# A change to a kernel

A Trainium2 kernel in raw Bass. Each change is traced through the code before it is run; then its result is given, and at the end why.

## The inputs

From the reference program:

~~~python
kernel_name = 'mk_gnn_preln_d1_gnn_r16_8da1f6'
~~~

The reference program's inputs, by name, type and shape:

~~~text
x: float32 [6250, 64]
src: int32 [206250]
dst: int32 [206250]
edge_attr_64: float32 [206250, 64]
L0_gnn_enc_node_w: float32 [64, 64]
L0_gnn_enc_node_b: float32 [64]
L0_gnn_enc_edge_w: float32 [64, 64]
L0_gnn_enc_edge_b: float32 [64]
L0_gnn_ln_g: float32 [4, 64]
L0_gnn_ln_b: float32 [4, 64]
L0_gnn_mlp1_w: float32 [4, 64, 128]
L0_gnn_mlp1_b: float32 [4, 128]
L0_gnn_mlp_ln_g: float32 [4, 128]
L0_gnn_mlp_ln_b: float32 [4, 128]
L0_gnn_mlp2_w: float32 [4, 128, 64]
L0_gnn_mlp2_b: float32 [4, 64]
L0_gnn_t: float32 [4]
~~~

## The kernel

This version passes the check below. Parts that the changes do not touch are left out, as marked.

~~~python
from contextlib import ExitStack
import numpy as np
import concourse.bass as bass
from concourse import mybir
from concourse.alu_op_type import AluOpType as ALU
FP32 = mybir.dt.float32
BF16 = mybir.dt.bfloat16
I32 = mybir.dt.int32
ACT = mybir.ActivationFunctionType
AX = mybir.AxisListType
EPS_MSG = 1e-07
# ... lines 12 to 21 stand in the diff
        self.mid = edges // 2
        self.b_tile = (self.mid - 64) // 128
# ... lines 24 to 31 left out
        assert self.ns_lo >= 128 * (self.pairs - 1) and self.ns_hi + self.NP < nodes + 128
        self.RP = 2 * self.NP + 128
# ... lines 34 to 45 stand in the diff
        self.SP = max(self.S)
        self.voff = [sum(self.V[:d]) for d in range(self.ND + 1)]
        self.units = [(0,)] + [(d, d + 1) for d in range(1, self.ND, 2)]
        self.where = {d: (u, i) for u, ds in enumerate(self.units) for i, d in enumerate(ds)}
        self.RT = self.NN + 1
        self.TC = -(--(-edges // 128) // 127)
        self.CH = 128 * self.TC
# ... lines 53 to 58 stand in the diff
               ("b", 128), ("g1", 1), ("bb1", 1), ("t", 1), ("flip", 1), ("move", 1)):
    PACK[_n] = (_at, _at + _w)
    _at += _w
PACK_COLS = _at
# ... lines 63 to 69 stand in the diff
    _at += _w
CONST_COLS = _at
KEEP_COLS = CONST["wn"][0]
class Count:
    def __init__(self, sem):
        self.sem, self.n = sem, 0
    def __call__(self, ins, by=1):
        ins.then_inc(self.sem, by)
        self.n += by
        return self.n
class Landed:
    def __init__(self, sem):
        self.sem, self.n = sem, 0
    def __call__(self, ins):
        ins.then_inc(self.sem, 16)
        self.n += 16
        return self.sem, self.n
def scratch(nc, S, T):
    def dram(name, shape, dt=FP32):
        T[name] = nc.dram_tensor(name, shape, dt, kind="Internal").ap()
    dram("tbl", [2 * S.RP, 64])
    dram("slotd", [128 * S.CH, 1], I32)
    dram("ovd", [128 * S.CH, 1])
    dram("srt", [S.NN, 4])
# ... lines 94 to 100 stand in the diff
    ND, G = S.ND, S.G
    top = ExitStack()
    def sb(name, shape, dt=FP32, ctx=None):
        return (ctx or top).enter_context(nc.sbuf_tensor(name, shape, dt))
    with top:
        sems = [top.enter_context(nc.semaphore(f"m{i}")) for i in range(56)]
        assert [s.num for s in sems] == list(range(sems[0].num, sems[0].num + len(sems)))
        names = iter(sems)
        pe_s, ve_s, ae_s = (next(names) for _ in range(3))
        ld_s = [next(names) for _ in range(8)]
        st_s = [next(names) for _ in range(8)]
        pk_s, io_s, x_s, e_s, o_s = (next(names) for _ in range(5))
        gq_s = [next(names) for _ in range(16)]
        def fresh():
            return Count(pe_s), Count(ve_s), Count(ae_s)
        def clear_all():
            nc.all_engine_barrier()
            GP.dma_reset(range(gq_s[0].num, gq_s[-1].num + 1))
            GP.sem_clear(range(sems[0].num, sems[-1].num + 1))
            nc.all_engine_barrier()
        def vwait(value):
            VE.wait_ge(ve_s, value)
        def awaits(engine, *tokens):
            for token in tokens:
                engine.wait_ge(*token)
        bank = [top.enter_context(nc.psum_tensor(f"bank{i}", [128, 512], FP32)) for i in range(8)]
# ... lines 127 to 129 left out
        ident, iota, be, prow, base, full, iota1, we = (
# ... lines 131 to 133 left out
        zpw = sb("zpw", [128, ND, 96])
        zp = zpw[:, :, :].bitcast(BF16)
        srt = sb("srt_t", [128, ND, 4])
# ... lines 137 to 169 left out
        def straight(steps):
            while True:
                try:
                    next(steps)
                except StopIteration as e:
                    return e.value
# ... lines 176 to 194 left out
        def encode_edges(P, A, ctx, begin):
            ea = sb("ea_in", [128, 4, 1024], FP32, ctx)
            es = sb("es_out", [128, 4, 1024], FP32, ctx)
            ea_l = [Landed(s) for s in st_s[0:4]]
            es_l = [Landed(s) for s in gq_s[0:4]]
            k_enc, k_ev, ea_at, es_at = {}, {}, {}, {}
            def load(b):
                if b >= 4:
                    SP.wait_ge(pe_s, k_enc[b - 4])
                ea_at[b] = ea_l[b % 4](SP.dma_start(
                    ea[:, b % 4, :], T["ea2"][:, 1024 * b:1024 * b + 1024]))
            for b in range(3):
                load(b)
            yield
            for b in range(S.SB):
                if b + 3 < S.SB:
                    load(b + 3)
                awaits(PE, ea_at[b])
                if b >= 2:
                    PE.wait_ge(ae_s, k_ev[b - 2])
                else:
                    awaits(PE, *begin())
                for q in range(8):
                    k = PE.matmul(
                        bank[2 * (b % 2) + q // 4][:, 128 * (q % 4):128 * (q % 4) + 128],
                        ea[:, b % 4, 128 * q:128 * q + 128], we, start=True, stop=True)
                k_enc[b] = P(k)
                AE.wait_ge(pe_s, k_enc[b])
                if b >= 4:
                    awaits(AE, es_at[b - 4])
                for q in (0, 1):
                    k_ev[b] = A(AE.copy(es[:, b % 4, 512 * q:512 * q + 512],
                                        bank[2 * (b % 2) + q][:, :]))
                AE.wait_ge(ae_s, k_ev[b])
                es_at[b] = es_l[b % 4](AE.dma_start(
                    T["enc"][2048 * b:2048 * b + 2048, :].rearrange("(p t) f -> p (t f)", t=16),
                    es[:, b % 4, :]))
                yield
            return [es_at[b] for b in range(S.SB - 4, S.SB)]
        def prepare():
            P, V, A = fresh()
            W = S.CH + 128
            with ExitStack() as pc:
# ... lines 238 to 260 stand in the diff
                sq = sb("sq", [128, 2, 512], FP32, pc)
                n2 = 2 * S.pairs
                mu = sb("mu", [128, 4, n2], FP32, pc)
                mui = sb("mui", [128, n2], I32, pc)
                one = sb("one", [128, 128], FP32, pc)
# ... lines 266 to 270 left out
                ni = sb("ni", [128, 3, ND], I32, pc)
# ... lines 272 to 274 left out
                tmp = sb("tmp", [128, ND], FP32, pc)
# ... lines 276 to 278 left out
                ov_l, srt_l = Landed(gq_s[10]), Landed(gq_s[11])
                z_l, w_l = Landed(st_s[5]), Landed(st_s[6])
# ... lines 281 to 284 left out
                got_s = s_l(SP.dma_start(sc[:, :], bass.AP(T["sl2"].tensor, 0,
                                                           [[S.CH, 128], [1, W]])))
                c_l(AE.dma_start(cst[:, :], T["cst"][:, KEEP_COLS:CONST_COLS]))
                got_c = c_l(AE.dma_start(keep[:, :], T["cst"][:, 0:KEEP_COLS]))
# ... lines 289 to 294 stand in the diff
                for _ in range(24):
                    PE.matmul(bank[7][:, 0:128], one[:, :], one[:, :], start=True, stop=True)
                awaits(PE, got_c, got_x)
                groups = [(g, min(4, S.pairs - g)) for g in range(0, S.pairs, 4)]
                k_q, k_v, k_p, k_m = {}, {}, {}, {}
                def variances(i):
                    g, n = groups[i]
                    PE.wait_ge(ae_s, k_q[i])
# ... lines 303 to 315 left out
                for i, (g, n) in enumerate(groups):
                    c0, w = 128 * g, 128 * n
                    if i >= 2:
                        PE.wait_ge(ae_s, k_q[i - 2])
# ... lines 320 to 323 left out
                    AE.wait_ge(pe_s, k)
                    if i >= 2:
                        AE.wait_ge(pe_s, k_v[i - 2])
# ... lines 327 to 333 stand in the diff
                awaits(VE, got_m, got_c)
                k_junk = {}
# ... lines 336 to 344 left out
                GP.wait_ge(ve_s, k)
                row_at, k_row = {}, {}
                def fetch_rows(d):
                    if d >= 4:
                        GP.wait_ge(ve_s, k_row[d - 4])
# ... lines 350 to 352 left out
                def count_rows():
# ... lines 354 to 357 left out
                    for d in range(ND):
                        awaits(VE, row_at[d])
# ... lines 360 to 370 left out
                awaits(VE, got_s, got_d)
# ... lines 372 to 384 left out
                N = S.CH + 64
# ... lines 386 to 407 left out
                k_rp = V(VE.scalar_tensor_tensor(rp, cf, 512.0, rl, ALU.mult, ALU.add))
                PE.wait_ge(ve_s, k_rp)
# ... lines 410 to 415 stand in the diff
                k = V(VE.tensor_reduce(ext[:, :], same[:, :], AX.X, ALU.min))
                vwait(k)
                V(VE.tensor_scalar(bad[:, 0:1], ext[:, :], 0.0, None, ALU.is_lt))
# ... lines 419 to 423 left out
                k = V(VE.tensor_scalar(sh[:, 0:N], sh[:, 0:N], 2, None, ALU.logical_shift_right))
                vwait(k)
                k_eight = V(VE.tensor_copy(eight, sh[:, 0:N]))
# ... lines 427 to 433 stand in the diff
                                                ALU.mult, ALU.add))
                    vwait(k)
                    k = V(VE.scalar_tensor_tensor(eq[:, 1, :], run[:, 0:N], 1.0, eq[:, 0, :],
                                                  ALU.is_equal, ALU.mult))
                    vwait(k)
# ... lines 439 to 445 stand in the diff
                vwait(k)
                k = V(VE.tensor_tensor(cell[:, 64:W], cell[:, 64:W], eight, ALU.add))
                k = V(VE.tensor_tensor_scan(run[:, 0:N], same[:, :], dup[:, :], 0.0,
# ... lines 449 to 455 stand in the diff
                k = V(VE.tensor_tensor(same[:, :], same[:, :], dup[:, :], ALU.mult))
                vwait(k)
# ... lines 458 to 461 left out
                k = V(VE.scalar_tensor_tensor(sh[:, 0:S.CH], sc[:, 128:W], 128.0,
                                              same[:, 64:N], ALU.mult, ALU.add))
# ... lines 464 to 482 stand in the diff
                k = straight(rsqrt_steps(V, mu[:, 0, :], mu[:, 1, :], mu[:, 2, :], mu[:, 3, :],
                                         mui[:, :], k))
                vwait(k)
                for i, (g, n) in enumerate(groups):
                    encode(i)
                    VE.wait_ge(pe_s, k_p[i])
# ... lines 489 to 493 left out
                vwait(k_m[len(groups) - 1])
                k_zo = V(VE.tensor_tensor(zo[:, :, :], zs[:, :, :], nb[:, None, :].broadcast_to(
                    [128, S.pairs, 128]), ALU.add))
                k_zz = V(VE.tensor_tensor(zs[:, :, :], zs[:, :, :], c["bn"][:, None, :]
                                          .broadcast_to([128, S.pairs, 128]), ALU.add))
# ... lines 499 to 505 left out
                for lo in (0, S.RT):
                    z_at = z_l(SP.dma_start(T["ztab"][lo:lo + 1, :], zrow[:, :]))
                vwait(k_zo)
                for j0, s in ((0, 0), (1, 1)):
                    n, at = S.pairs - j0, S.pairs * s
# ... lines 511 to 520 left out
                for lo in (1, S.RT + 1):
                    z_at = z_l(SP.dma_start(T["ztab"][lo:lo + S.NN, 64:160].rearrange(
                        "(b p) c -> p b c", p=128), zpw[:, :, :]))
                vwait(k_deg)
                V(VE.tensor_copy(oneb[:, :], one[:, :]))
                V(VE.tensor_copy(lowb[:, :], c["lower"]))
                NB = 64 * ND
                flat = key[:, :, :].rearrange("p a b -> p (a b)")[:, 0:NB]
# ... lines 529 to 538 stand in the diff
                vwait(k)
                k = V(VE.tensor_tensor(ov, ov, tmp[:, :], ALU.mult))
# ... lines 541 to 545 left out
                for i, a in enumerate(range(0, NB, 512)):
                    w = min(512, NB - a)
                    if i >= 2:
                        PE.wait_ge(ae_s, k_b[i - 2])
# ... lines 550 to 554 left out
                    AE.wait_ge(pe_s, k)
                    k_b[i] = A(AE.copy(before[:, a:a + w], bank[4 + i % 2][:, 0:w]))
                    VE.wait_ge(pe_s, k)
# ... lines 558 to 564 left out
                VE.wait_ge(ae_s, k_b[len(k_b) - 1])
# ... lines 566 to 575 left out
                GP.wait_ge(ve_s, k)
# ... lines 577 to 580 left out
                awaits(SP, srt_at)
                got_r = r_l(SP.dma_start(srt[:, :, :], T["srt"].rearrange("(d p) c -> p d c",
                                                                          p=128)))
                awaits(VE, got_r, got_t)
# ... lines 585 to 599 left out
                VE.wait_ge(pe_s, k)
                k = V(VE.tensor_reduce(tot[:, 0:1], bank[4][:, 0:5], AX.X, ALU.add))
                vwait(k)
# ... lines 603 to 609 stand in the diff
            with ExitStack() as fc:
                z = sb("z", [128, S.pairs, 128], FP32, fc)
                npd = sb("npd", [128, ND], FP32, fc)
                wri = sb("wri", [128, ND], I32, fc)
                dci = sb("dci", [128, ND], I32, fc)
                outi = sb("outi", [128, ND], I32, fc)
                ovi = sb("ovi", [128, S.voff[-1]], I32, fc)
# ... lines 617 to 619 left out
                VE.memset(h[:, :, :], 0.0).then_inc(e_s, 1)
                VE.wait_ge(e_s, 1)
                VE.sem_clear(e_s)
# ... lines 623 to 633 left out
                with nc.Fori(0, S.L - 1) as i:
                    layer(i, "mid", layer_args)
# ... lines 636 to 642 stand in the diff
            assert max(KP) <= 128 and max(MP) <= 128
            rpi = sb("rpi", [128, ND], I32, yc)
            cmb = sb("cmb", [128, 2, 2, 64], I32, yc)
# ... lines 646 to 649 left out
            edge = sb("edge", [128, 2, 64 * max(KP + MP)], FP32, yc)
# ... lines 651 to 654 left out
            code = sb("code", [128, 2, 128], FP32, yc)
            lct = sb("lct", [128, S.first], BF16, yc)
            lcf = sb("lcf", [128, G - S.first], FP32, yc)
            cbf = sb("cbf", [128, 2, 512], FP32, yc)
            idb = sb("idb", [128, 128], BF16, yc)
            cb = sb("cb", [128, 4, 512], BF16, yc)
# ... lines 661 to 666 stand in the diff
            V(VE.tensor_tensor(npd[:, :], full, srt[:, :, 1], ALU.subtract))
# ... lines 668 to 677 stand in the diff
            def fetch(u):
                for i, d in enumerate(units[u]):
                    if u >= 2:
                        GP.wait_ge(ve_s, k["kc"][u - 2])
# ... lines 682 to 684 left out
                if u >= 2:
                    awaits(GP, at["cell"][u - 2])
# ... lines 687 to 694 left out
            def fill(work, to, *waits):
                m = n_fill[0]
                n_fill[0] += 1
                if m >= 4:
                    PE.wait_ge(ae_s, k["ev"][m - 4])
                q, src = work(bank[4 + m % 4])
                q = P(q)
                AE.wait_ge(pe_s, q)
# ... lines 703 to 706 left out
            def turn_codes(u):
                kk, n = K[u], M[u]
                awaits(VE, at["cmb"][u])
                for i, d in enumerate(units[u]):
# ... lines 711 to 717 left out
                    if u:
                        VE.wait_ge(pe_s, k["turned"])
# ... lines 720 to 733 left out
            def turn_edges(u):
                awaits(PE, at["edge"][u])
# ... lines 736 to 746 left out
            def spread(u):
                kp, mp = KP[u], MP[u]
                VE.wait_ge(ae_s, k["kct"][u])
                for a in range(0, 128, 7):
# ... lines 751 to 753 left out
                    if g >= 3:
                        VE.wait_ge(pe_s, k["put"][g - 3])
# ... lines 756 to 760 left out
                    if a == 0:
                        PE.wait_ge(ae_s, k["byk"])
# ... lines 763 to 772 left out
            def turn_back(u):
                mp = MP[u]
                PE.wait_ge(ae_s, k["bys"])
# ... lines 776 to 791 left out
                SP.wait_ge(ae_s, q)
                for i, d in enumerate(units[u]):
                    a = 64 * M[u] * i
# ... lines 795 to 848 stand in the diff
                elif wide == 2:
                    to = to.rearrange("p (a t i) -> p a t i", t=2, i=128)
                    for t in (0, 1):
                        q = V(VE.tensor_scalar(
                            to[:, :, t, :], wave.rearrange("p (a i) -> p a i", i=128),
                            prow[:, t:t + 1], None, ALU.is_equal))
                else:
                    for j in range(len(four)):
                        q = V(VE.tensor_tensor(
                            to[:, 1024 * j:1024 * j + 1024].rearrange("p (t i) -> p t i", i=128),
# ... lines 859 to 864 stand in the diff
                    for steps in list(two):
                        try:
                            next(steps)
# ... lines 868 to 885 stand in the diff
                        both.append(turn_edges(u + 1))
# ... lines 887 to 898 stand in the diff
            (z, h, npd, wri, dci, outi, ovi, xb, gb, mx, top_x, cm, ds, nt, zb, zr) = args
            final = tag == "last"
            P, V, A = fresh()
            lc = ExitStack()
            with lc:
# ... lines 904 to 906 left out
                oh = sb("oh_" + tag, [128, 2, 128 * S.ones[-1]], BF16, lc)
                xg = zr if final else None
                gps = bank[0:4]
                both, NA, NB = bank[4:6], bank[6], bank[7]
# ... lines 911 to 919 left out
                at = {n: {} for n in ("x", "oh", "g", "xg")}
# ... lines 921 to 938 left out
                def load_oh(d):
                    if d >= 2:
                        SP.wait_ge(pe_s, k["pass"][d - 2])
# ... lines 942 to 944 left out
                def gathers(d):
                    if d >= 2:
                        GP.wait_ge(ve_s, k["over"][d - 2])
# ... lines 948 to 952 left out
                def passes(d, j):
                    if j == 0:
                        awaits(PE, at["oh"][d])
# ... lines 956 to 971 left out
                def add(d, j):
                    if j == 0:
                        awaits(VE, at["x"][d])
                    VE.wait_ge(pe_s, k["pass"][d, j])
                    lo, hi = 8 * j, min(G, 8 * j + 8)
                    x = x_of(d, lo, hi)
                    k["add"][d] = V(VE.tensor_tensor(x, gps[j % n_gp][:, 0:64 * (hi - lo)], x,
                                                     ALU.add))
# ... lines 980 to 982 left out
                def over(d):
                    awaits(VE, at["g"][d], at["x"][d])
                    x = x_of(d, G, S.S[d])
                    k["over"][d] = V(VE.tensor_tensor(x, gb[d % 2][:, 0:64 * S.V[d]], x, ALU.add))
                def most(d):
                    n, src = S.S[d], xb[d % 2]
                    q = max(k["over"][d], k["add"][d])
                    if d >= 2:
                        VE.wait_ge(ae_s, k["cm"][d - 2])
# ... lines 992 to 1007 left out
                def sub(d, i):
# ... lines 1009 to 1011 left out
                    if n >= n_ep:
                        VE.wait_ge(pe_s, k["sums"][ring_user[n - n_ep]])
# ... lines 1014 to 1023 left out
                def mul(d, i):
                    a, b = slices(d)[i]
                    r = ring(d, i)
                    VE.wait_ge(ae_s, k["exp"][d, i])
# ... lines 1028 to 1041 left out
                def fold(d):
                    u, i = S.where[d]
                    VE.wait_ge(pe_s, k["sums"][d, len(slices(d)) - 1])
# ... lines 1045 to 1051 left out
                def node_unit(u):
# ... lines 1053 to 1151 left out
                    parts = zb[:, r, :, 64:160].bitcast(BF16)
# ... lines 1153 to 1167 left out
                now = {"unit": None, "part": None}
                def steps(n, last):
                    for _ in range(n):
                        if now["unit"] and now["part"] != last:
                            part = next(now["unit"], "end")
# ... lines 1173 to 1192 left out
                row0 = (S.L - 1) % 2 * S.RT + 1 if final else (number % 2) * S.RT + 1
# ... lines 1194 to 1251 left out
        def general_layers(gs):
            NP, NT = S.NP, S.NT
# ... lines 1254 to 1263 left out
            we, wn, bn, cen, ms = (gcst[:, slice(*CONST[n])] for n in ("we", "wn", "bn", "cen",
# ... lines 1265 to 1274 left out
            P, V, A = fresh()
            with ExitStack() as pc:
# ... lines 1277 to 1283 left out
                zo = sb("gzo", [128, 4, 128], FP32, pc)
# ... lines 1285 to 1367 left out
            def node_pair(j, cnt, row0, n_io):
                P, V, A = cnt
# ... lines 1370 to 1448 left out
            def general():
                with ExitStack() as gc:
# ... lines 1451 to 1469 left out
                    def one_tile(sweep, s, t):
                        P, V, A = fresh()
# ... lines 1472 to 1506 left out
                        def col(tile, i):
# ... lines 1508 to 1532 left out
            last = S.pairs - 1
            out_parts = [(0, 1)] + ([(1, last)] if last > 1 else []) + [(last, last + 1)]
            ov = h[:, :, :].rearrange("p j (s f) -> p j s f", s=2)
# ... lines 1536 to 1551 left out
            with nc.Fori(0, S.L) as number:
                SP.dma_start(pack[:, :], T["pack"][bass.ds(number, 1), :, :].rearrange(
                    "a p c -> (a p) c")).then_inc(pk_s, 16)
                row0 = ((number + 1) % 2) * S.RP
                nodes = {}
                P, V, A = fresh()
# ... lines 1558 to 1578 left out
def lay_out(S, a):
    N, E, NP, NT = S.N, S.E, S.NP, S.NT
# ... lines 1581 to 1621 left out
    part = np.arange(128, dtype=f32)[:, None]
# ... lines 1623 to 1652 left out
def kernel(**inputs):
# ... lines 1654 to 1656 left out
    S = Shapes(a["x"].shape[0], a["src"].shape[0], a["L0_gnn_t"].shape[0])
    laid = lay_out(S, a)
    nc = bacc.Bacc("TRN2", target_bir_lowering=False, num_devices=1)
    T = {k: nc.dram_tensor("in_" + k, list(v.shape), mybir.dt.from_np(v.dtype),
                           kind="ExternalInput").ap() for k, v in laid.items()}
    T["out"] = nc.dram_tensor("out_0", [S.front + S.NN, 64], FP32, kind="ExternalOutput").ap()
# ... lines 1663 to 1666 left out
~~~

## The check

Each version is built for the chip and then run in the instruction-level simulator with its race detector on. The run must end, and the outputs must be finite and agree with the reference within bounds. A version can fail by a data race, a semaphore race, a deadlock, NaN or inf, wrong values, a read of memory that it has not written, or a refusal by the build. The simulator fills memory that was never written with NaN and refuses most reads of bytes that still belong to an earlier tile.

## Change 1, to the kernel above

~~~diff
--- before.py
+++ after.py
@@ -12,10 +12,11 @@
 LN_EPS = 1e-05
 NEG = -3.0e38
 RSQRT_SEED = 0x5F3759DF
-OVER = (35, 20, 18, 17, 17, 16, 15, 15, 14, 14, 13, 13, 13, 12, 12, 12, 12, 11, 11, 11, 11, 10,
-        10, 10, 10, 10, 9, 9, 9, 9, 8, 8, 8, 8, 8, 7, 7, 7, 7, 6, 6, 6, 6, 5, 5, 5, 4, 4, 3)
+OVER = (39, 22, 20, 19, 18, 18, 17, 16, 16, 16, 15, 15, 15, 14, 14, 14, 13, 13, 13, 13, 12, 12, 12,
+        12, 11, 11, 11, 11, 11, 10, 10, 10, 10, 9, 9, 9, 9, 8, 8, 8, 8, 7, 7, 7, 6, 6, 5, 5, 4)
 OH_PARTS = 8
-EDGES = (64,) + (56,) * 6 + (48,) * 18 + (45,) * 5 + (42,) * 19
+EDGES = (64,) + (54,) * 2 + (50,) * 2 + (48,) * 4 + (46,) * 8 + (44,) * 8 + (42,) * 8 + (40,) * 16
+SCATTERED = 16
 class Shapes:
     def __init__(self, nodes, edges, layers):
         self.N, self.E, self.L = nodes, edges, layers
@@ -34,12 +35,12 @@
         self.ND = -(-nodes // 128)
         self.NN = 128 * self.ND
         assert self.ND == len(OVER) == len(EDGES) == 2 * self.pairs - 1
-        self.first = 1 + self.ND // 2
+        self.first, self.eight = 1 + self.ND // 2, 3
         self.groups = [(0, 1)] + [(b, 2) for b in range(1, self.ND, 2)]
-        self.groups += [(b, 8) for b in range(1, self.ND, 8)]
+        self.groups += [(b, 8) for b in range(8 * self.eight - 7, self.ND, 8)]
         self.G = len(self.groups)
         self.ones = [sum(n for _, n in self.groups[:s]) for s in range(self.G + 1)]
-        assert self.ND % 8 == 1 and self.G == 31
+        assert self.ND % 8 == 1 and self.G == 29
         self.V = OVER
         self.K = EDGES
         self.S = [self.G + v for v in self.V]
@@ -53,6 +54,8 @@
         self.NC = -(-edges // 512)
         self.SB = -(-(edges + 64) // 2048)
         self.at = [128 * sum(self.S[:d]) for d in range(self.ND + 1)]
+        self.put = list(range(self.ND - SCATTERED, self.ND))
+        assert SCATTERED % 2 == 0 and len({self.K[d] for d in self.put}) == 1
 PACK = {}
 _at = 0
 for _n, _w in (("w1", 256), ("w2", 64), ("b1", 256), ("b2", 128), ("g", 128),
@@ -63,7 +66,7 @@
 CONST = {}
 _at = 0
 for _n, _w in (("ident", 128), ("iota", 128), ("be", 128), ("prow", 8),
-               ("base", 31), ("full", 49), ("iota1", 128), ("we", 128), ("wn", 128), ("bn", 128), ("cen", 128),
+               ("base", 29), ("full", 49), ("iota1", 128), ("we", 128), ("wn", 128), ("bn", 128), ("cen", 128),
                ("ms", 2), ("lower", 128), ("shift", 128), ("wrap", 128), ("node", 49),
                ("bins", 64), ("most_v", 49), ("most_k", 49), ("real", 49)):
     CONST[_n] = (_at, _at + _w)
@@ -94,7 +97,7 @@
     dram("zraw", [S.NN, 64])
     dram("ztab", [2 * S.RT, 160])
     dram("enc", [2048 * S.SB, 64])
-    dram("ecell", [S.at[-1], 64])
+    dram("ecell", [S.at[-1] + 128, 64])
     dram("ohd", [S.ND, OH_PARTS, 128, 128 * S.ones[-1] // OH_PARTS], BF16)
 def build(nc, S, T):
     PE, VE, AE, GP, SP = nc.tensor, nc.vector, nc.scalar, nc.gpsimd, nc.sync
@@ -238,23 +241,24 @@
                 cst = sb("cst", [128, CONST_COLS - KEEP_COLS], FP32, pc)
                 c = {n: cst[:, a - KEEP_COLS:b - KEEP_COLS] for n, (a, b) in CONST.items()
                      if a >= KEEP_COLS}
-                dc = sb("dc", [128, W], I32, pc)
-                sc = sb("sc", [128, W], I32, pc)
+                ints = sb("ints", [128, 2, W], I32, pc)
+                floats = sb("floats", [128, 2, W], FP32, pc)
+                dc, sc = ints[:, 0, :], ints[:, 1, :]
+                cell, run = floats[:, 0, :], floats[:, 1, :]
                 sh = sb("sh", [128, W], I32, pc)
-                cell = sb("cell", [128, W], FP32, pc)
                 key = sb("key", [128, 2, W], BF16, pc)
                 eq = sb("eq", [128, 2, S.CH + 64], BF16, pc)
                 dup = sb("dup", [128, S.CH + 64], BF16, pc)
                 same = sb("same", [128, S.CH + 64], FP32, pc)
-                run = sb("run", [128, W], FP32, pc)
                 smp = sb("smp", [128, S.NC], I32, pc)
                 rw = sb("rw", [128, 4, 576], I32, pc)
                 junk = sb("junk", [128, 3, 576], BF16, pc)
+                clr = sb("clr", [128, 64 * S.S[S.put[0]]], FP32, pc)
                 tin = sb("tin", [128, S.L], FP32, pc)
                 xt = sb("xt", [128, S.NP], FP32, pc)
                 zs = sb("zs", [128, S.pairs, 128], FP32, pc)
                 zo = sb("zo", [128, S.pairs, 128], FP32, pc)
-                sh2 = run[:, :].bitcast(I32)
+                sh2 = run.bitcast(I32)
                 eight, win = key[:, 0, 0:S.CH + 64], key[:, 1, 0:S.CH + 64]
                 xr = zo[:, :, :].rearrange("p j c -> p (j c)")
                 rest = sb("rest", [128, S.pairs, 64], FP32, pc)
@@ -289,6 +293,7 @@
                 got_x = x_l(AE.dma_start(xt[:, :], T["xt2"]))
                 got_t = t_l(AE.dma_start(tin[:, :], bass.AP(T["t"].tensor, 0,
                                                             [[0, 128], [1, S.L]])))
+                GP.memset(clr[:, :], 0.0).then_inc(e_s, 1)
                 k_one = V(VE.memset(one[:, :], 1.0))
                 V(VE.memset(zrow[:, :], 0.0))
                 PE.wait_ge(ve_s, k_one)
@@ -327,7 +332,9 @@
                     A(AE.activation(sq[:, i % 2, 0:w], bank[i % 2][:, 0:w], ACT.Square))
                     k_q[i] = A(AE.activation(xr[:, c0:c0 + w], bank[i % 2][:, 0:w], ACT.Relu))
                 variances(len(groups) - 1)
-                encoded = straight(encode_edges(P, A, pc, lambda: [(ae_s, k_q[len(groups) - 1])]))
+                encoding = encode_edges(P, A, pc, lambda: [(ae_s, k_q[len(groups) - 1])])
+                for _ in range(1 + 3 * S.SB // 4):
+                    next(encoding)
                 nodes = c["node"]
                 cf, rl, rp, rend, deg, ov, rank = (nod[:, i, 0:ND] for i in range(7))
                 V(VE.memset(nod[:, 2, ND:ND + 1], float(S.E)))
@@ -410,6 +417,13 @@
                 PE.matmul(bank[4][:, 0:ND], c["shift"], nod[:, 2, 0:ND], start=True, stop=False)
                 k_sh = P(PE.matmul(bank[4][:, 0:ND], c["wrap"], nod[:, 2, 1:ND + 1],
                                    start=False, stop=True))
+                VE.wait_ge(pe_s, k_sh)
+                k_re = V(VE.tensor_copy(rend, bank[4][:, 0:ND]))
+                k_e = V(VE.tensor_scalar(tmp[:, :], bank[4][:, 0:ND], -1.0, 0.0, ALU.add, ALU.max))
+                vwait(k_e)
+                k_oi = V(VE.tensor_copy(ni[:, 1, :], tmp[:, :]))
+                k_deg = V(VE.tensor_tensor(deg, rend, rp, ALU.subtract))
+                encoded = straight(encoding)
                 k_same = V(VE.tensor_tensor(same[:, :], dc[:, 64:W], dc[:, 63:W - 1],
                                             ALU.subtract))
                 vwait(k_same)
@@ -427,7 +441,7 @@
                 k_win = V(VE.memset(win, 0.0))
                 for j in range(S.G - S.first):
                     vwait(max(k_eight, k_win))
-                    k = V(VE.scalar_tensor_tensor(eq[:, 0, :], eight, j + 1.0, dup[:, :],
+                    k = V(VE.scalar_tensor_tensor(eq[:, 0, :], eight, float(S.eight + j), dup[:, :],
                                                   ALU.is_equal, ALU.mult))
                     vwait(max(k, k_same))
                     k = V(VE.tensor_tensor_scan(run[:, 0:N], same[:, :], eq[:, 0, :], 0.0,
@@ -439,7 +453,7 @@
                     k_win = V(VE.tensor_tensor(win, win, eq[:, 1, :], ALU.add))
                 vwait(k_win)
                 V(VE.tensor_tensor(dup[:, :], dup[:, :], win, ALU.subtract))
-                k = V(VE.scalar_tensor_tensor(eight, eight, S.first - 1.0, cell[:, 64:W],
+                k = V(VE.scalar_tensor_tensor(eight, eight, float(S.first - S.eight), cell[:, 64:W],
                                               ALU.add, ALU.subtract))
                 vwait(k)
                 k = V(VE.tensor_tensor(eight, eight, win, ALU.mult))
@@ -449,7 +463,14 @@
                                             ALU.mult, ALU.add))
                 vwait(k)
                 SP.wait_ge(ve_s, k)
-                w_l(SP.dma_start(T["ovd"].rearrange("(p c) o -> p (c o)", p=128), run[:, 64:N]))
+                v_at = Landed(st_s[7])(SP.dma_start(T["ovd"].rearrange("(p c) o -> p (c o)", p=128),
+                                                    run[:, 64:N]))
+                GP.wait_ge(ve_s, k_oi)
+                awaits(GP, v_at)
+                for d in range(ND):
+                    ov_at = ov_l(GP.indirect_dma_start(
+                        ov[:, d:d + 1], None, T["ovd"],
+                        bass.IndirectOffsetOnAxis(ap=ni[:, 1, d:d + 1], axis=0)))
                 k = V(VE.scalar_tensor_tensor(same[:, :], run[:, 0:N], float(G - 1), cell[:, 64:W],
                                               ALU.add, ALU.subtract))
                 vwait(k)
@@ -464,19 +485,11 @@
                 SP.wait_ge(ve_s, k)
                 w_at = w_l(SP.dma_start(T["slotd"].rearrange("(p c) o -> p (c o)", p=128),
                                         sh[:, 0:S.CH]))
-                VE.wait_ge(pe_s, k_sh)
-                k_re = V(VE.tensor_copy(rend, bank[4][:, 0:ND]))
-                k_e = V(VE.tensor_scalar(tmp[:, :], bank[4][:, 0:ND], -1.0, 0.0, ALU.add, ALU.max))
-                vwait(k_e)
-                k_oi = V(VE.tensor_copy(ni[:, 1, :], tmp[:, :]))
-                vwait(k_oi)
-                k_deg = V(VE.tensor_tensor(deg, rend, rp, ALU.subtract))
-                GP.wait_ge(ve_s, k_oi)
-                awaits(GP, w_at)
-                for d in range(ND):
-                    ov_at = ov_l(GP.indirect_dma_start(
-                        ov[:, d:d + 1], None, T["ovd"],
-                        bass.IndirectOffsetOnAxis(ap=ni[:, 1, d:d + 1], axis=0)))
+                zero_l = Landed(st_s[4])
+                SP.wait_ge(e_s, 1)
+                for d in S.put:
+                    c_at = zero_l(SP.dma_start(T["ecell"][S.at[d]:S.at[d + 1], :].rearrange(
+                        "(p s) f -> p (s f)", p=128), clr[:, 0:64 * S.S[d]]))
                 V(VE.tensor_tensor(nb[:, :], c["bn"], be, ALU.add))
                 VE.wait_ge(pe_s, k_v[len(groups) - 1])
                 k = V(VE.tensor_scalar(mu[:, 0, :], bank[7][:, 0:n2], LN_EPS, None, ALU.add))
@@ -529,10 +542,9 @@
                 ohr = flat.rearrange("p (b d) -> p b d", b=64)
                 zero = eq[:, :, :].rearrange("p a b -> p (a b)")[:, 0:NB]
                 before = xt[:, 0:NB]
-                total, scan = (t[:, :, :].rearrange("p j c -> p (j c)")[:, 0:NB] for t in (zo, zs))
+                total, scan = (t.rearrange("p a w -> p (a w)")[:, 0:NB] for t in (
+                    ints[:, :, :].bitcast(FP32), floats[:, :, :]))
                 k_zero = V(VE.memset(zero, 0.0))
-                for e in (VE, AE):
-                    awaits(e, z_at)
                 vwait(k_zero)
                 k = V(VE.tensor_scalar(tmp[:, :], deg, 0.0, None, ALU.is_gt))
                 awaits(VE, ov_at)
@@ -603,7 +615,7 @@
                 k = V(VE.tensor_scalar(tot[:, 1:2], tot[:, 0:1], 0.0, None, ALU.is_equal))
                 vwait(k)
                 k_fast = V(VE.tensor_copy(flag[:, :], tot[:, 1:2]))
-                awaits(SP, z_at, *encoded)
+                awaits(SP, z_at, w_at, c_at, *encoded)
                 for e in (PE, VE, AE, GP, SP):
                     e.wait_ge(ve_s, k_fast)
         def sorted_path():
@@ -636,7 +648,8 @@
                 layer(S.L - 1, "last", layer_args)
         def lay(z, npd, wri, dci, outi, ovi, yc):
             P, V, A = fresh()
-            units, last = S.units, len(S.units) - 1
+            units = S.units[:-SCATTERED // 2]
+            last = len(units) - 1
             K = [S.K[ds[0]] for ds in units]
             M = [S.S[ds[0]] for ds in units]
             KP, MP = ([len(ds) * v[u] for u, ds in enumerate(units)] for v in (K, M))
@@ -661,6 +674,21 @@
             oh = sb("oh_lay", [128, 128 * S.ones[-1]], BF16, yc)
             cm_l, ed_l = ([Landed(s) for s in gq_s[a:a + 2]] for a in (4, 8))
             zg_l, oh_l = Landed(gq_s[6]), Landed(st_s[3])
+            KS, half = S.K[S.put[0]], S.K[S.put[0]] // 2
+            rph = sb("rph", [128, ND], I32, yc)
+            row0 = sb("row0", [128, 2], FP32, yc)
+            pcm = sb("pcm", [128, 2, KS], I32, yc)
+            psl = sb("psl", [128, 2, KS], I32, yc)
+            pval = sb("pval", [128, KS], FP32, yc)
+            psk = sb("psk", [128, 2, KS], FP32, yc)
+            psr = sb("psr", [128, 2, KS], FP32, yc)
+            pto = sb("pto", [128, KS], FP32, yc)
+            ptg = sb("ptg", [128, 2, KS], I32, yc)
+            prows = zpw[:, :, :].rearrange("p b c -> p (b c)")[
+                :, 21 * max(MP):21 * max(MP) + 128 * half].rearrange("p (h w) -> p h w", h=2)
+            pcode = sb("pcode", [128, 64], FP32, yc)
+            hit = sb("hit", [128, 20 * KS], FP32, yc)
+            pcm_l, pe_l, sc_l = ([Landed(s) for s in gq_s[a:a + 2]] for a in (10, 12, 14))
             ec_l = [Landed(s) for s in st_s[4:6]]
             k_rpi = V(VE.tensor_copy(rpi[:, :], srt[:, :, 0]))
             k_dci = V(VE.tensor_copy(dci[:, :], srt[:, :, 2]))
@@ -668,10 +696,13 @@
             V(VE.tensor_scalar(wri[:, :], srt[:, :, 2], float(S.RT + 1), None, ALU.add))
             V(VE.tensor_scalar(outi[:, :], srt[:, :, 2], float(S.front), None, ALU.add))
             k_idb = V(VE.tensor_copy(idb[:, :], ident))
+            k_rph = V(VE.tensor_scalar(rph[:, :], srt[:, :, 0], float(half), None, ALU.add))
+            k_row0 = V(VE.tensor_scalar(row0[:, 1:2], prow[:, 0:1], float(S.at[-1]), None,
+                                        ALU.add))
             k_z = V(VE.memset(z[:, 0, 64:128], 0.0))
             k = {n: {} for n in ("kc", "kct", "ev", "hot", "spread", "put", "code", "bc", "cast",
-                                 "eq", "split")}
-            at = {n: {} for n in ("cmb", "edge", "cell", "oh")}
+                                 "eq", "split", "ptg", "pick")}
+            at = {n: {} for n in ("cmb", "edge", "cell", "oh", "pcm", "prows", "sc")}
             n_fill, n_hot, n_four = [0], [0], [0]
             fours = [[0]] + [list(range(a, min(a + 4, S.first))) for a in range(1, S.first, 4)]
             fours += [list(range(a, min(a + 4, G))) for a in range(S.first, G, 4)]
@@ -795,54 +826,56 @@
                     at["cell"][u] = ec_l[u % 2](SP.dma_start(
                         T["ecell"][S.at[d]:S.at[d + 1], :].rearrange("(p s) f -> p (s f)", p=128),
                         edge[:, u % 2, a:a + 64 * S.S[d]]))
-            def matrices(u):
+            def unit_matrices(u):
+                VE.wait_ge(ae_s, k["code"][u])
                 for i, d in enumerate(units[u]):
-                    own = code[:, u % 2, M[u] * i:M[u] * i + S.S[d]]
-                    VE.wait_ge(ae_s, k["code"][u])
-                    if n_four[0]:
-                        VE.wait_ge(pe_s, k["bc"][n_four[0] - 1])
-                    V(VE.tensor_tensor(lcf[:, :], own[:, S.first:G], base[:, S.first:G],
-                                       ALU.subtract))
-                    k_lc = V(VE.tensor_tensor(lct[:, :], own[:, 0:S.first], base[:, 0:S.first],
-                                              ALU.subtract))
-                    k["split"][u] = V(VE.tensor_copy(ovi[:, S.voff[d]:S.voff[d + 1]],
-                                                     own[:, G:S.S[d]]))
-                    then = None
-                    for four in fours + [None]:
-                        if four:
-                            m = n_four[0]
-                            n_four[0] += 1
-                            PE.wait_ge(ve_s, max(k_lc, k_idb))
-                            if m >= 4:
-                                PE.wait_ge(ae_s, k["cast"][m - 4])
-                            wide = S.groups[four[0]][1]
-                            for j, s in enumerate(four):
-                                if wide < 8:
-                                    col, by = lct[:, s:s + 1], idb[:, :]
-                                else:
-                                    col, by = lcf[:, s - S.first:s - S.first + 1], ident
-                                q = PE.matmul(bank[m % 4][:, 128 * j:128 * j + 128],
-                                              col.broadcast_to([128, 128]), by, start=True,
-                                              stop=True)
-                            k["bc"][m] = P(q)
-                            AE.wait_ge(pe_s, k["bc"][m])
-                            if m >= 4:
-                                AE.wait_ge(ve_s, k["eq"][m - 4])
-                            w = 128 * len(four)
-                            wave = cb[:, m % 4, 0:w] if wide < 8 else cbf[:, m % 2, 0:w]
-                            k["cast"][m] = A(AE.copy(wave, bank[m % 4][:, 0:w]))
-                        if then:
-                            compare(d, *then)
-                        then = (m, four, wide, wave) if four else None
-                        yield
-                    SP.wait_ge(ve_s, k["eq"][n_four[0] - 1])
-                    at["oh"][d] = oh_l(SP.dma_start(
-                        T["ohd"][d].rearrange("c p w -> p c w"),
-                        oh[:, :].rearrange("p (c w) -> p c w", c=OH_PARTS)))
+                    yield from matrices(d, code[:, u % 2, M[u] * i:M[u] * i + S.S[d]])
+                k["split"][u] = k["split", units[u][-1]]
+            def matrices(d, own):
+                if n_four[0]:
+                    VE.wait_ge(pe_s, k["bc"][n_four[0] - 1])
+                V(VE.tensor_tensor(lcf[:, :], own[:, S.first:G], base[:, S.first:G],
+                                   ALU.subtract))
+                k_lc = V(VE.tensor_tensor(lct[:, :], own[:, 0:S.first], base[:, 0:S.first],
+                                          ALU.subtract))
+                k["split", d] = V(VE.tensor_copy(ovi[:, S.voff[d]:S.voff[d + 1]],
+                                                 own[:, G:S.S[d]]))
+                then = None
+                for four in fours + [None]:
+                    if four:
+                        m = n_four[0]
+                        n_four[0] += 1
+                        PE.wait_ge(ve_s, max(k_lc, k_idb))
+                        if m >= 4:
+                            PE.wait_ge(ae_s, k["cast"][m - 4])
+                        wide = S.groups[four[0]][1]
+                        for j, s in enumerate(four):
+                            if wide < 8:
+                                col, by = lct[:, s:s + 1], idb[:, :]
+                            else:
+                                col, by = lcf[:, s - S.first:s - S.first + 1], ident
+                            q = PE.matmul(bank[m % 4][:, 128 * j:128 * j + 128],
+                                          col.broadcast_to([128, 128]), by, start=True,
+                                          stop=True)
+                        k["bc"][m] = P(q)
+                        AE.wait_ge(pe_s, k["bc"][m])
+                        if m >= 4:
+                            AE.wait_ge(ve_s, k["eq"][m - 4])
+                        w = 128 * len(four)
+                        wave = cb[:, m % 4, 0:w] if wide < 8 else cbf[:, m % 2, 0:w]
+                        k["cast"][m] = A(AE.copy(wave, bank[m % 4][:, 0:w]))
+                    if then:
+                        compare(d, *then)
+                    then = (m, four, wide, wave) if four else None
+                    yield
+                SP.wait_ge(ve_s, k["eq"][n_four[0] - 1])
+                at["oh"][d] = at["oh"]["last"] = oh_l(SP.dma_start(
+                    T["ohd"][d].rearrange("c p w -> p c w"),
+                    oh[:, :].rearrange("p (c w) -> p c w", c=OH_PARTS)))
             def compare(d, m, four, wide, wave):
                 VE.wait_ge(ae_s, k["cast"][m])
-                if four[0] == 0 and d:
-                    awaits(VE, at["oh"][d - 1])
+                if four[0] == 0 and "last" in at["oh"]:
+                    awaits(VE, at["oh"]["last"])
                 to = oh[:, 128 * S.ones[four[0]]:128 * S.ones[four[-1] + 1]]
                 if wide == 1:
                     q = V(VE.tensor_scalar(to, wave, prow[:, 0:1], None, ALU.is_equal))
@@ -859,6 +892,93 @@
                             wave[:, 128 * j:128 * j + 128][:, None, :].broadcast_to([128, 8, 128]),
                             prow[:, :, None].broadcast_to([128, 8, 128]), ALU.is_equal))
                 k["eq"][m] = q
+            def fetch_half(j, h):
+                if j:
+                    awaits(GP, at["sc"][j - 1, h])
+                d, start = S.put[j], (rpi, rph)[h]
+                at["prows"][j, h] = pe_l[h](GP.indirect_dma_start(
+                    prows[:, h, :], None, T["enc"],
+                    bass.IndirectOffsetOnAxis(ap=start[:, d:d + 1], axis=0)))
+            def fetch_slots(j):
+                d = S.put[j]
+                u, i = S.where[d]
+                if j >= 2:
+                    GP.wait_ge(ve_s, k["ptg"][j - 2])
+                at["pcm"][j] = pcm_l[j % 2](GP.indirect_dma_start(
+                    pcm[:, j % 2, :], None, T["slotd"],
+                    bass.IndirectOffsetOnAxis(ap=rpi[:, d:d + 1], axis=0)))
+                at["z"] = zg_l(GP.indirect_dma_start(
+                    z[:, u, 64 * i:64 * i + 64], None, T["zraw"],
+                    bass.IndirectOffsetOnAxis(ap=dci[:, d:d + 1], axis=0)))
+            def targets(j):
+                d, r = S.put[j], j % 2
+                if j >= 2:
+                    vwait(k["pick"][j - 2])
+                    awaits(VE, at["sc"][j - 2, 1])
+                q0 = V(VE.tensor_scalar(row0[:, 0:1], prow[:, 0:1], S.S[d] - 1.0,
+                                        float(S.at[d] - S.at[-1]), ALU.mult, ALU.add))
+                q1 = V(VE.tensor_scalar(pval[:, :], iota[:, 0:KS], srt[:, d, 1:2], None,
+                                        ALU.is_lt))
+                awaits(VE, at["pcm"][j])
+                q2 = V(VE.tensor_scalar(psl[:, 0, :], pcm[:, r, :], 127, None, ALU.bitwise_and))
+                q3 = V(VE.tensor_scalar(psl[:, 1, :], pcm[:, r, :], 7, None,
+                                        ALU.logical_shift_right))
+                vwait(max(q0, q1, q2))
+                q = V(VE.scalar_tensor_tensor(pto[:, :], psl[:, 0, :], row0[:, 0:1], pval[:, :],
+                                              ALU.add, ALU.mult))
+                V(VE.scalar_tensor_tensor(psk[:, r, :], psl[:, 0, :], 1.0, pval[:, :], ALU.add,
+                                          ALU.mult))
+                vwait(max(q3, q, k_row0))
+                V(VE.tensor_scalar(psr[:, r, :], psl[:, 1, :], 1.0, None, ALU.add))
+                k["ptg"][j] = V(VE.tensor_scalar(ptg[:, r, :], pto[:, :], row0[:, 1:2], None,
+                                                 ALU.add))
+                vwait(k["ptg"][j])
+            def scattering():
+                fetch_slots(0)
+                fetch_half(0, 0)
+                fetch_half(0, 1)
+                targets(0)
+                for j in range(SCATTERED):
+                    if j + 1 < SCATTERED:
+                        fetch_slots(j + 1)
+                    for e in range(KS):
+                        h = e // half
+                        if e % half == 0:
+                            awaits(GP, at["prows"][j, h])
+                            GP.wait_ge(ve_s, k["ptg"][j])
+                        a = 64 * (e % half)
+                        at["sc"][j, h] = sc_l[h](GP.indirect_dma_start(
+                            T["ecell"], bass.IndirectOffsetOnAxis(ap=ptg[:, j % 2, e:e + 1],
+                                                                  axis=0),
+                            prows[:, h, a:a + 64], None))
+                        if e == 5 and j:
+                            fetch_half(j, 1)
+                        if e == half + 5 and j + 1 < SCATTERED:
+                            fetch_half(j + 1, 0)
+                            targets(j + 1)
+                        yield
+            def put_matrices(j):
+                d, r = S.put[j], j % 2
+                vwait(k["ptg"][j])
+                if j:
+                    vwait(k["split", S.put[j - 1]])
+                for a in range(0, S.S[d], 20):
+                    n = min(20, S.S[d] - a)
+                    now = hit[:, 0:n * KS].rearrange("p (s k) -> p s k", k=KS)
+                    if a:
+                        vwait(q)
+                    q = V(VE.tensor_tensor(
+                        now, iota1[:, a:a + n][:, :, None].broadcast_to([128, n, KS]),
+                        psk[:, r, :][:, None, :].broadcast_to([128, n, KS]), ALU.is_equal))
+                    vwait(q)
+                    q = V(VE.tensor_tensor(now, now, psr[:, r, :][:, None, :].broadcast_to(
+                        [128, n, KS]), ALU.mult))
+                    vwait(q)
+                    q = V(VE.tensor_reduce(pcode[:, a:a + n], now, AX.X, ALU.add))
+                    yield
+                vwait(q)
+                k["pick"][j] = q
+                yield from matrices(d, pcode[:, 0:S.S[d]])
             def one_by_one(*two):
                 two = list(two)
                 while two:
@@ -868,18 +988,27 @@
                             yield
                         except StopIteration:
                             two.remove(steps)
-            GP.wait_ge(ve_s, max(k_z, k_rpi, k_dci))
+            def chained(*parts):
+                for part in parts:
+                    yield from part
+            scatters = scattering()
+            each = -(-SCATTERED * KS // (2 * len(units)))
+            def scatter(n):
+                for _ in range(n):
+                    next(scatters, None)
+            GP.wait_ge(ve_s, max(k_z, k_rpi, k_dci, k_rph))
             fetch(0)
             fetch(1)
             turn_codes(0)
             for _ in turn_edges(0):
                 pass
-            making, owed = iter(()), 0.0
+            making = iter(())
             for u in range(len(units) + 1):
                 if u <= last:
                     for i, _ in enumerate(spread(u)):
-                        if i % 2:
+                        for _ in range(1 + i % 2):
                             next(making, None)
+                    scatter(each)
                     both = [turn_back(u)]
                     if u < last:
                         turn_codes(u + 1)
@@ -887,12 +1016,19 @@
                     for i, _ in enumerate(one_by_one(*both)):
                         if i % 2:
                             next(making, None)
+                    scatter(each)
                     if u + 2 <= last:
                         fetch(u + 2)
                 for _ in making:
                     pass
-                making = matrices(u) if u <= last else iter(())
-            awaits(SP, *(at["cell"][u] for u in (last - 1, last)), at["oh"][ND - 1], at["z"])
+                making = chained(*([put_matrices(u)] if u < SCATTERED else []),
+                                 *([unit_matrices(u)] if u <= last else []))
+            for _ in scatters:
+                pass
+            for _ in making:
+                pass
+            awaits(SP, *(at["cell"][u] for u in (last - 1, last)), at["oh"]["last"], at["z"],
+                   *(at["sc"][SCATTERED - 1, h] for h in (0, 1)))
             vwait(V.n)
             clear_all()
         def layer(number, tag, args):
~~~

### Trace

1. Hunks in order.
 - OVER, EDGES and SCATTERED change. `eight`=3, G=29, and `put` holds the last 16 tiles.
 - CONST `base` is 29 wide; `ecell` gains 128 rows.
 - prepare: dc/sc move into `ints`, cell/run into `floats`, and `clr` is new, set by GP with an `e_s` increment.
 - `encode_edges` is split, and the rend/deg block moves up.
 - The eight constants change. `ovd` goes on st_s[7], and the ov gathers move up.
 - Zeroing DMAs go on st_s[4]. total/scan move from zo/zs to ints/floats. The end wait gains w_at and c_at.
 - lay: units are cut, new tiles and gq_s[10..15] are added, `matrices` is split per tile, and `scattering`, `targets`, `put_matrices` and the main loop are new.

2. Tables. OVER has 49 entries: 39, 22, 20, and so on to 4. EDGES is 1+2+2+4+8+8+8+16 = 49. Groups are 1 + 24 + blocks 17, 25, 33, 41 = 29, as asserted. ones[-1] = 1+48+32 = 81, and 128*81/8 = 1296 is whole. `put` is 33..48, all with K=40. `S.units[:-SCATTERED // 2]` is `[:-8]`, leaving 17 units over tiles 0..32, so last=16. KP peaks at 108 and MP at 2*(29+22)=102, both within 128.

3. Do the constants still name the right slot? The old pair was eight==j+1 and slot eight+24, so block 1 went to slot 25. The new pair is 3+j and eight+22, so id 3 (blocks 17..24) goes to slot 25, which is group (17, 8). They agree. The filling of `base` in `lay_out` is left out.

4. Split encoding. The first part makes `1 + 3*SB//4` steps, and `straight(encoding)` finishes and returns the tokens. PE meets `wait_ge(ve_s, k_rp)` and k_sh between the parts. The printed encoder waits name only PE, AE and DMA tokens issued earlier, so no cycle forms. It uses banks 0..3, while k_sh uses bank 4. VE waits k_sh before reading bank 4. `vwait(k_e)` also covers the earlier k_re, which `deg` needs. The dropped `vwait(k_oi)` guarded tmp, whose next write comes many vwaits later.

5. total/scan space. They need NB = 64*49 = 3136 words from 2W. The unchanged `flat` takes 3136 from `key` [128,2,W], so 2W suffices. Could the ovd DMA still be reading `run` when scan is written? GP waits v_at before the ov gathers, and VE waits `ov_at` before this stretch, which closes that path. zo and zs are no longer overwritten, so the z_at waits on VE and AE may go; SP still waits z_at at the end. w_at no longer reaches VE, which leaves sh under the slotd DMA. Any reuse of sh would stand in left-out lines; the printed lines show none.

6. Zeroing. clr is 64*38 words, 9728 bytes, and S.S falls from 38 to 33 over `put`, so each slice fits. SP waits e_s>=1 after the GP memset. c_at is the final total on st_s[4] and SP awaits it. The clear between prepare and lay is left out; fresh counters in lay already need it, and it covers e_s. zero_l and v_at have their own semaphores among the printed uses.

7. Space. In lay, oh shrinks by 16*128*2 = 4096 bytes and edge by 2*64*4*4 = 2048, against about 5.6 KB of new tiles. prows ends at 21*102+2560 = 4702 words, and zpw has 49*96 = 4704. Whether the left-out hot ring stays below 2142 words is unseen; three slots of 7*MP fit exactly. prepare grows by clr, and its full total cannot be formed.

8. Target arithmetic. row0[0] = p*(S-1)+at[d]-at[-1] and row0[1] = p+at[-1]. A valid edge gives slot+p*S+at[d], which matches the `(p s)` layout. A padded edge gives at[-1]+p, inside the 128 extra rows. Indices within one DMA are distinct. Values stay far below 2^24. psk is slot+1 or 0 against iota1, and psr is sc+1, consistent with ztab row 0 as the zero row.

9. Scatter ring, j=0. Slots and both halves are fetched, targets(0) runs, and e=0..19 go on gq_s[14], e=20..39 on gq_s[15]. At e=25, `fetch_half(1,0)` waits all 20 DMAs of half 0 (320), then targets(1). At j=1, e=5, `fetch_half(1,1)` waits 320 on gq_s[15] before any later increment there. So each wait can be met only by its own increments. targets(2) overwrites ptg[0] after VE waits sc[0,1]; GP had waited sc[0,0] before issuing the last of those, so half 0 is covered as well. pcm slots are refilled only after ptg[j-2]. prows are refilled only after the sc wait.

10. Do the Python keys exist in time? each = ceil(640/34) = 19, or 38 steps a unit. targets(2) sits at step 65, in u=1's second batch; put_matrices(0) set pick[0] in u=1's spread, where 28 steps of making run. targets(15) sits at step 585, inside u=15, and put_matrices(15) runs in u=16. In general 40u-15 < 38(u+1) holds to u=15. 646 steps cover 640. All waits name earlier-issued work, so no deadlock appears.

11. put_matrices. hit holds 20*40 = 800 words, with vwait around each of the three passes. pcode is rewritten only after `k["split", S.put[j-1]]`. lcf/lct wait on the last bc. oh waits `at["oh"]["last"]` at each tile's first compare. cbf is used at m=7, 15, 23, always slot 1, and the eq[m-4] wait passes the earlier use at m-8.

12. Are the dummy rows safe? For a node of degree 30, DMAs e=30..39 all write row at[-1]+p with no wait between them. The Trainium skill's DMA page says two DMAs on one queue are not ordered. The bytes are never read, so values are unharmed, but it is a genuine unordered write pair in DRAM. Whether the detector resolves indirect scatter rows is not shown. Real rows are unique, and SP's cell writes cover other tiles.

13. End of lay. SP awaits the last two cells, oh, z, and sc[15,0] and sc[15,1]; the z token is cumulative on one semaphore. clear_all follows.

14. Weighing. Arithmetic, rings and key order all close. The riskiest access is the repeated dummy-row scatter, unordered but never read; its real-row counterpart closes with `awaits(SP, ... at["sc"][SCATTERED - 1, h])`. A pass is the likelier forecast, with a DRAM data race as the main alternative.

Verdict before the run: it passes the check (chance of passing: 66 in 100).

### Result

The version failed with a data race.

~~~text
RaceCondition: Single-core race (core 0)
WRITE(ecell) without proper synchronization with prior op WRITE(ecell) that updates m39 to 80, but this WRITE only waited on m39 >= 0. Both are SDMA packets (numbered per (queue, engine) ring, over the whole run, in the order their producers registered them): prior is packet #186 on SWDGE queue 0 (qPoolDynamic) engine 5; current is packet #187 on SWDGE queue 0 (qPoolDynamic) engine 5: same ring (engine 5), but no packet from #186 up to (not including) #187 carries DMB or WB, and a bit on the later packet itself orders nothing before it. Remedy: DMB or WB on the earlier packet (or one between t [cut]
Prior Instruction I-4093 :  PL DMACopy out=[dt.float32@ecell_set:[[64, 258560], [1, 64]]] in=[dt.float32@zpw_set+3678:[[4704, 128], [1, 64]], dt.int32@ptg_set+24:[[80, 128], [1, 1]], R[Pool_last_index_4091]] queue=qPoolDynamic mode=Copy oob_is_err=True cce_op=AluOpType.bypass single_packet=False ant_dge_precooked=False  update:S[m39]+=16
Current Instruction I-4096 :  PL DMACopy out=[dt.float32@ecell_set:[[64, 258560], [1, 64]]] in=[dt.float32@zpw_set+3742:[[4704, 128], [1, 64]], dt.int32@ptg_set+25:[[80, 128], [1, 1]], R[Pool_last_index_4094]] queue=qPoolDynamic mode=Copy oob_is_err=True cce_op=AluOpType.bypass single_packet=False ant_dge_precooked=False  update:S[m39]+=16
~~~

## Trying a fix

Step 12 found it: m39 is `gq_s[15]`, and I-4093 and I-4096 scatter columns 24 and 25 of `ptg`, tile j=0, to one dummy row. The message's remedy is cut. Each `e` needs its own 128 dummy rows; across tiles `fetch_half` already orders an `e`.

~~~diff
--- before.py
+++ after.py
@@ -98,5 +98,5 @@
     dram("ztab", [2 * S.RT, 160])
     dram("enc", [2048 * S.SB, 64])
-    dram("ecell", [S.at[-1] + 128, 64])
+    dram("ecell", [S.at[-1] + 128 * S.K[S.put[0]], 64])
     dram("ohd", [S.ND, OH_PARTS, 128, 128 * S.ones[-1] // OH_PARTS], BF16)
 def build(nc, S, T):
@@ -927,8 +927,14 @@
                 q = V(VE.scalar_tensor_tensor(pto[:, :], psl[:, 0, :], row0[:, 0:1], pval[:, :],
                                               ALU.add, ALU.mult))
-                V(VE.scalar_tensor_tensor(psk[:, r, :], psl[:, 0, :], 1.0, pval[:, :], ALU.add,
-                                          ALU.mult))
+                q = V(VE.scalar_tensor_tensor(psk[:, r, :], psl[:, 0, :], 1.0, pval[:, :], ALU.add,
+                                              ALU.mult))
                 vwait(max(q3, q, k_row0))
                 V(VE.tensor_scalar(psr[:, r, :], psl[:, 1, :], 1.0, None, ALU.add))
+                q = V(VE.scalar_tensor_tensor(pval[:, :], iota1[:, 0:KS], srt[:, d, 1:2],
+                                              iota[:, 0:KS], ALU.is_gt, ALU.mult))
+                vwait(q)
+                q = V(VE.scalar_tensor_tensor(pto[:, :], pval[:, :], 128.0, pto[:, :],
+                                              ALU.mult, ALU.add))
+                vwait(q)
                 k["ptg"][j] = V(VE.tensor_scalar(ptg[:, r, :], pto[:, :], row0[:, 1:2], None,
                                                  ALU.add))
~~~

A padded edge now goes to row at[-1]+128*e+p, below at[-1]+5120, while a valid edge adds zero. No two scatters in flight share a row, and the same `e` of the next tile follows the wait on `sc`. `pval` is reused after `psk`, so no SBUF is added, and values stay below 2^24. What remains is a fault hidden behind the first, such as `prows` meeting the left-out ring in `zpw`. Chance of passing: 77 in 100.

The patched version passed the check.

The run confirms that separate spare rows remove the race, and no hidden second fault showed, though the patched version was not run on a chip. The patch cures the fault: the unordered pair no longer shares bytes, and no wait is added between scatters. It gives up 4,992 more rows of `ecell` and adds two vector operations, each with a `vwait`, to each call of `targets`. The row arithmetic takes `iota` to hold `e`, `iota1` to hold `e+1` and `srt[:, d, 1:2]` to hold the node's degree; the lines that fill them are left out, and the pass agrees with that reading.

## Why change 1 failed

The rule is in the message: on one ring a later packet's write is not ordered after an earlier packet's write without DMB or WB. The DMA page of the Trainium skill agrees that one queue does not make an earlier DMA's write finish before a later DMA's, so two such writes need a completion wait between them, or must go to different rows.

Before the change no scatter wrote `ecell`. SP wrote each tile's own slice `S.at[d]:S.at[d + 1]`, and there were no spare rows to share.

On a chip (not run) the two writes are truly unordered, but they hit rows past every tile's `S.at[d]:S.at[d + 1]`. Their order affects only padding, so only the checker objects.

The trace in hindsight. Step 12 found the real fault, then discounted it because "The bytes are never read" and because the detector's view of indirect rows was not shown. The check fails on an unordered pair of writes to the same bytes, whether or not the bytes are read. Nothing supported the assumption that indirect rows escape it.

The printed code settled it. The spare area had one row per partition, and no wait on `at["sc"]` between two scatters of one half of a tile counts the first of them. Step 14 should have ranked a race as near certain wherever a node in a `put` tile has several padded edges.

Step 14 closes the real-row scatters with the final SP `awaits`. That orders them before what comes after `clear_all`, but not one scatter against another. Real rows are safe because they are unique, as step 12 itself said. The ring waits of step 9 hold, and the patch relies on them when the next tile reuses a spare row.

To carry over. When a change scatters padded elements to a spare row through successive indirect DMAs, check that the spare rows differ between DMAs with no completion wait between them. This check reports the unordered write pair even if nothing reads the row.
